# A change to a kernel

A Trainium2 kernel in Tile. Each change is traced through the code before it is run; then its result is given, and at the end why.

## The inputs

From the reference program:

~~~python
kernel_name = 'mk_adj_preln_d2_adj_64_8a1050'
~~~

The reference program's inputs, by name, type and shape:

~~~text
x: float32 [4096, 64]
adj: float32 [4096, 4096]
L0_gnn_weight: float32 [64, 64]
L0_gnn_bias: float32 [64]
L1_gnn_weight: float32 [64, 64]
L1_gnn_bias: float32 [64]
~~~

## The kernel

This version passes the check below. Parts that the changes do not touch are left out, as marked.

~~~python
import math
from contextlib import ExitStack
import numpy as np
import concourse.bass as bass
import concourse.tile as tile
from concourse import mybir
from concourse.masks import make_identity, make_lower_triangular
from concourse._compat import with_exitstack
F32 = mybir.dt.float32
BF16 = mybir.dt.bfloat16
F8 = mybir.dt.float8e4
AF = mybir.ActivationFunctionType
ALU = mybir.AluOpType
AX = mybir.AxisListType
PSUM = bass.MemoryType.PSUM
P = 128
LN_EPS = 1e-5
MIN_NORM = 1e-15
DEG_MIN = 1e-8
MAX_NEIGH = 100.0
CLIP2 = 2.0 * math.atanh(float(np.float32(1.0 - 1e-5)))
HALF_CLIP2 = float(np.float32(CLIP2 / 2.0))
CLIP2 = 2.0 * HALF_CLIP2
U_MIN = 2e-4
U_SLOPE = 2.0 * (2.0 / 3.0 - 8.0 / 15.0 * U_MIN)
Y_MIN = 2.0 ** -24
B_MIN = 1e-7
LN_SHIFT = 34
LN2 = math.log(2.0)
BIG = 128.0
W_SHIFT = 26
I32 = mybir.dt.int32
QR = 1024
CHUNK = 256
CAND = 24
MORE = 8
MAIN = 64
LIST = 104
TAIL = LIST - MAIN
REST = 64
# ... lines 41 to 51 left out
):
    nc = tc.nc
    N, D = x.shape
    NB = N // P
    SB = 4
    SW = SB * P
    NS = NB // SB
    DA = D + 2
    x_v = x.rearrange("(b p) c -> p b c", p=P)
    out_v = out.rearrange("(b p) c -> p b c", p=P)
    const = ctx.enter_context(tc.tile_pool(name="const", bufs=1))
    maskp = ctx.enter_context(tc.tile_pool(name="mask", bufs=1))
    vp = ctx.enter_context(tc.tile_pool(name="vp", bufs=1, space=bass.MemoryType.DRAM))
    nc.scalar.preload_act_table_set("natural_log_exp_and_others")
    ident = const.tile([P, P], F32, name="ident")
    make_identity(nc, ident)
    ones = const.tile([P, P], F32, name="ones")
    nc.vector.memset(ones, 1.0)
    shp_c = const.tile([P, 1], F32, name="shp_c")
    nc.vector.memset(shp_c, 0.5 * LN_SHIFT * LN2)
    shm_c = const.tile([P, 1], F32, name="shm_c")
    nc.vector.memset(shm_c, -0.5 * LN_SHIFT * LN2)
    low_c = const.tile([P, 1], F32, name="low_c")
    nc.vector.memset(low_c, U_SLOPE * U_MIN)
    one_deg = const.tile([P, D + 3], BF16, name="one_deg")
    nc.vector.memset(one_deg, 0.0)
    nc.vector.memset(one_deg[:, D + 2 : D + 3], 1.0)
    ident_b = const.tile([P, P], BF16, name="ident_b")
    nc.vector.tensor_copy(ident_b, ident)
    w0_sb = const.tile([D, D], F32, name="w0_sb")
    nc.scalar.dma_start(out=w0_sb, in_=w0)
    w1_sb = const.tile([D, D], F32, name="w1_sb")
    nc.scalar.dma_start(out=w1_sb, in_=w1)
    b0_sb = const.tile([P, D], F32, name="b0_sb")
    nc.scalar.dma_start(out=b0_sb, in_=b0.partition_broadcast(P))
    b1_sb = const.tile([P, D], F32, name="b1_sb")
    nc.scalar.dma_start(out=b1_sb, in_=b1.partition_broadcast(P))
    def cols(t, n=D):
        return t.unsqueeze(2).to_broadcast([t.shape[0], t.shape[1], n])
    def layernorm_relu(pool, xin, h, sq):
        mean = pool.tile([P, NB], F32, name="ln_mean")
        ve = pool.tile([P, NB], F32, name="ln_ve")
        r = pool.tile([P, NB], F32, name="ln_r")
        t = pool.tile([P, NB], F32, name="ln_t")
# ... lines 96 to 108 left out
    masks = [maskp.tile([P, NB, SW], F8, name=f"mask{s}") for s in range(NS)]
    v_dram = vp.tile([N, D], F32, name="v_dram")
    with ExitStack() as l0:
        keep = l0.enter_context(tc.tile_pool(name="keep", bufs=1))
        hb = keep.tile([P, NB, DA + 1], F32, name="hb")
        lhs = keep.tile([DA, N], F32, name="lhs")
        bv = keep.tile([P, NB], F32, name="bv")
        ab = keep.tile([P, NB], F32, name="ab")
        rb = keep.tile([P, NB], F32, name="rb")
        sg = keep.tile([P, NB], F32, name="sg")
        nsg = keep.tile([P, NB], F32, name="nsg")
        kap = keep.tile([P, NB], F32, name="kap")
        with tc.tile_pool(name="prep", bufs=1) as prep, tc.tile_pool(
            name="prep_ps", bufs=2, space=PSUM
        ) as pps:
            xin = prep.tile([P, NB, D], F32, name="xin")
            nc.sync.dma_start(out=xin, in_=x_v)
            h = prep.tile([P, NB, D], F32, name="h")
            sq = prep.tile([P, NB, D], F32, name="sq")
            x2 = prep.tile([P, NB], F32, name="x2")
# ... lines 129 to 144 left out
            for g in range(NS):
                tp = pps.tile([P, SW], F32, name="tp")
# ... lines 147 to 149 left out
        adjp = l0.enter_context(tc.tile_pool(name="adjp", bufs=4))
        work = l0.enter_context(tc.tile_pool(name="work", bufs=4))
        work3 = l0.enter_context(tc.tile_pool(name="work3", bufs=3))
        work2 = l0.enter_context(tc.tile_pool(name="work2", bufs=2))
        side = l0.enter_context(tc.tile_pool(name="side", bufs=2))
        fin = l0.enter_context(tc.tile_pool(name="fin", bufs=1))
        ps_u = l0.enter_context(tc.tile_pool(name="ps_u", bufs=2, space=PSUM))
        ps_a = l0.enter_context(tc.tile_pool(name="ps_a", bufs=2, space=PSUM))
        ps_g = l0.enter_context(tc.tile_pool(name="ps_g", bufs=2, space=PSUM))
        ps_m = l0.enter_context(tc.tile_pool(name="ps_m", bufs=2, space=PSUM))
        def group(s):
            hb2 = fin.tile([P, SB, DA], F32, name="hb2")
# ... lines 162 to 165 left out
            tp = ps_m.tile([P, SW], F32, name="mi")
            for k in range(SB):
                nc.tensor.transpose(tp[0:DA, bass.ts(k, P)], hb2[:, k, :], ident)
            rhs = side.tile([DA, SW], F32, name="rhs")
            nc.scalar.copy(rhs, tp[0:DA, :])
            sp = ps_m.tile([P, SW], F32, name="mi")
            for k in range(SB):
                dg = fin.tile([P, P], F32, name="dg")
# ... lines 174 to 176 left out
            sgb = side.tile([P, SW], BF16, name="sgb")
            nc.scalar.copy(sgb, sp)
            return {
                "rhs": rhs,
                "sgb": sgb,
                "g": ps_g.tile([P, SW], F32, name="g"),
            }
        def load(s, j):
            a_sb = adjp.tile([P, SB, P], F32, name="a_sb")
            nc.sync.dma_start(
                out=a_sb,
                in_=adj[bass.ts(s, SW), bass.ts(j, P)].rearrange("(b p) f -> p b f", p=P),
            )
            return a_sb
        def distance(t):
            j, gr = t["j"], t["gr"]
            u_ps = ps_u.tile([P, SW], F32, name="u_ps")
# ... lines 194 to 196 left out
            t["u"] = u = work.tile([P, SW], F32, name="u")
            t["q"] = q = work3.tile([P, SW], F32, name="q")
            t["d"] = d = work3.tile([P, SW], F32, name="d")
            t["r"] = r = work.tile([P, SW], F32, name="r")
# ... lines 201 to 207 left out
        def sum_roots(t):
            nc.gpsimd.tensor_tensor(t["u"], t["u"], t["q"], ALU.add)
        def arcsinh(t):
            nc.scalar.activation(t["u"], t["u"], AF.Ln, bias=1.0, scale=2.0)
        def clip(t):
            j, u, q = t["j"], t["u"], t["q"]
            nc.vector.tensor_scalar(
                q, t["gr"]["sgb"], nsg[:, j : j + 1], HALF_CLIP2, ALU.mult, ALU.add
            )
            nc.vector.scalar_tensor_tensor(u, u, CLIP2, q, ALU.min, ALU.max)
        def weigh_edges(t):
            nc.gpsimd.tensor_tensor(t["r"], t["u"], t["r"], ALU.mult)
            nc.gpsimd.tensor_tensor(t["r"], t["r"], t["d"], ALU.add)
        def transpose(t):
            a_ps = ps_a.tile([P, SW], BF16, name="a_ps")
            upper = t["a"].bitcast(BF16)
            for k in range(SB):
                nc.tensor.transpose(a_ps[:, bass.ts(k, P)], upper[:, k, 1 : 2 * P : 2], ident_b)
            nc.scalar.activation(masks[t["s"]][:, t["j"], :], a_ps, AF.Copy, saturate=False)
        def aggregate(t):
            s, j, r = t["s"], t["j"], t["r"]
            at = masks[s][:, j, :]
            g = t["gr"]["g"][0 : DA + 1, :]
            nc.tensor.matmul(g, lhsT=one_deg, rhs=at, start=(j == 0), stop=False)
            nc.vector.tensor_tensor(r, at, r, ALU.mult)
            nc.tensor.matmul(g, lhsT=hb[:, j, :], rhs=r, start=False, stop=(j == NB - 1))
        def finish(s, gr):
            bs = bass.ts(s, SB)
            gs = fin.tile([DA + 1, SW], F32, name="gs")
            nc.scalar.copy(gs, gr["g"][0 : DA + 1, :])
            gp = ps_m.tile([P, SW], F32, name="mi")
# ... lines 239 to 241 left out
            gc = fin.tile([P, SB, DA + 1], F32, name="gc")
            nc.vector.tensor_copy(gc, gpv)
            kd = fin.tile([P, SB], F32, name="kd")
            av = fin.tile([P, SB], F32, name="av")
            dt = fin.tile([P, SB], F32, name="dt")
            tmp = fin.tile([P, SB, D], F32, name="tmp")
# ... lines 248 to 265 left out
            tp = ps_m.tile([P, SW], F32, name="mi")
            for k in range(SB):
                nc.tensor.transpose(tp[0:D, bass.ts(k, P)], tmp[:, k, :], ident)
            at = fin.tile([DA + 1, SW], F32, name="gs")
            nc.scalar.copy(at[0:D, :], tp[0:D, :])
            tr = ps_m.tile([P, SW], F32, name="mi")
# ... lines 272 to 286 left out
        tiles = [(s, j) for s in range(NS) for j in range(NB)]
        live = {}
# ... lines 289 to 311 left out
    l1 = ctx.enter_context(tc.tile_pool(name="l1", bufs=1))
    x1 = l1.tile([P, NB, D], F32, name="x1")
    sup = l1.tile([P, NB, 2 * D], BF16, name="sup")
    sup3 = l1.tile([P, NB, D], BF16, name="sup3")
    tri_f = l1.tile([P, P], F32, name="tri_f")
    make_lower_triangular(nc, tri_f, val=1.0, diag=False)
    nc.vector.scalar_tensor_tensor(tri_f, ident, -BIG, tri_f, ALU.mult, ALU.add)
    before = l1.tile([P, P], BF16, name="before")
    nc.vector.tensor_copy(before, tri_f)
    rest = l1.tile([P, P], BF16, name="rest")
    nc.vector.tensor_scalar(rest, tri_f, -1.0, 1.0, ALU.mult, ALU.add)
    w_c = l1.tile([P, 1], F32, name="w_c")
    nc.vector.memset(w_c, -(BIG + W_SHIFT) * LN2)
    pair = l1.tile([P, D], F32, name="pair")
    nc.vector.tensor_tensor(pair, ident[:, 0:D], ident[:, D : 2 * D], ALU.add)
    rows = l1.tile([P, NB], mybir.dt.int32, name="rows")
    nc.gpsimd.iota(rows, pattern=[[P, NB]], base=0, channel_multiplier=1)
    with tc.tile_pool(name="mid", bufs=1) as mid, tc.tile_pool(name="mid2", bufs=2) as mid2, tc.tile_pool(
        name="mid_ps", bufs=2, space=PSUM
    ) as mps:
        nc.sync.dma_start(out=x1, in_=x_v)
        h = mid.tile([P, NB, D], F32, name="h1")
        sq = mid.tile([P, NB, D], F32, name="sq1")
        vn = mid.tile([P, NB], F32, name="vn")
        th = mid.tile([P, NB], F32, name="th")
        v_all = mid.tile([P, NB, D], F32, name="v_all")
# ... lines 338 to 354 left out
        for g in range(NS):
            bs = bass.ts(g, SB)
            tp = mps.tile([P, SW], F32, name="tp1")
            for k in range(SB):
                nc.tensor.transpose(tp[0:D, bass.ts(k, P)], h[:, g * SB + k, :], ident)
            ht = mid2.tile([D, SW], F32, name="ht")
            nc.scalar.copy(ht, tp[0:D, :])
            sp = mps.tile([P, SB, D], F32, name="sp1")
# ... lines 363 to 366 left out
            res = mid2.tile([P, SB, D], F32, name="res")
# ... lines 368 to 374 left out
    wk = ctx.enter_context(tc.tile_pool(name="wk", bufs=8))
    fk = ctx.enter_context(tc.tile_pool(name="fk", bufs=2))
    def write(s, o_ps, pool):
        bs = bass.ts(s, SB)
        ot = fk.tile([P, SW], F32, name="ot")
        nc.scalar.mul(ot, o_ps, 2.0**W_SHIFT)
        rp = pool.tile([P, SW], F32, name=f"t{s % 4}")
# ... lines 382 to 386 left out
        o_sb = fk.tile([P, SB, D], F32, name="o_sb")
        nc.vector.tensor_tensor(o_sb, rpv, x1[:, bs, :], ALU.add)
        nc.sync.dma_start(out=out_v[:, bs, :], in_=o_sb)
    for half in range(2):
        with tc.tile_pool(name=f"ps_t{half}", bufs=1, space=PSUM) as ps_t, tc.tile_pool(
            name=f"ps_o{half}", bufs=1, space=PSUM
        ) as ps_o:
            groups = range(half * 4, half * 4 + 4)
            t_ps = {s: ps_t.tile([P, SW], F32, name=f"t{s % 4}") for s in groups}
            o_ps = {s: ps_o.tile([P, SW], F32, name=f"o{s % 4}") for s in groups}
            def gather(j, ws):
                for s, w in ws.items():
                    nc.tensor.matmul(
                        o_ps[s], lhsT=sup[:, j, :], rhs=w, start=(j == NB - 1), stop=(j == 0)
                    )
                for s, w in ws.items():
                    nc.tensor.matmul(
                        o_ps[s][0:D, :],
                        lhsT=sup3[:, j, :],
                        rhs=w,
                        start=False,
                        stop=(j == 0),
                        skip_group_check=True,
                    )
            with tc.manual_schedule():
                prev = None
                for j in reversed(range(NB)):
                    for s in groups:
                        nc.tensor.matmul(
# ... lines 416 to 418 left out
                            start=(j == NB - 1),
                            stop=True,
                            skip_group_check=True,
                        )
                    if prev is not None:
                        gather(*prev)
                    ws = {}
                    for s in groups:
                        ws[s] = wk.tile([P, SW], BF16, name="w")
                        nc.scalar.activation(ws[s], t_ps[s], AF.Exp, bias=w_c, scale=-LN2)
                    if j:
                        for s in groups:
                            nc.tensor.matmul(
# ... lines 432 to 435 left out
                                stop=False,
                                skip_group_check=True,
                            )
                    prev = (j, ws)
# ... lines 440 to 453 left out
):
    nc = tc.nc
    N, D = x.shape
    NB = N // P
    SB = 4
    SW = SB * P
    NS = NB // SB
    NQ = N // QR
    QB = QR // P
    NG = P // 16
    BL = NG + 1
    DT = D + 1
    HALF = N // 2
    UC = 512
    UT = HALF // UC
    x_v = x.rearrange("(b p) c -> p b c", p=P)
    out_v = out.rearrange("(b p) c -> p b c", p=P)
    dram = ctx.enter_context(tc.tile_pool(name="dram", bufs=1, space=bass.MemoryType.DRAM))
    tab_d = dram.tile([N, DT], F32, name="tab_d")
    z_d = dram.tile([N, D], F32, name="z_d")
    x1_d = dram.tile([N, D], F32, name="x1_d")
    sup_d = dram.tile([N, 3 * D], BF16, name="sup_d")
    tail_d = [dram.tile([P, 2, TAIL // 2], F32, name=f"tail_d{q}") for q in range(NQ)]
    flag_d = dram.tile([1, 1], I32, name="flag_d")
    def by_rows(t):
        return t.rearrange("(b p) c -> p b c", p=P)
    with ExitStack() as fast:
        const = fast.enter_context(tc.tile_pool(name="const", bufs=1))
        maskp = fast.enter_context(tc.tile_pool(name="mask", bufs=1))
        nc.scalar.preload_act_table_set("natural_log_exp_and_others")
        ident = const.tile([P, P], F32, name="ident")
        make_identity(nc, ident)
        ident_b = const.tile([P, P], BF16, name="ident_b")
        nc.vector.tensor_copy(ident_b, ident)
        shp_c = const.tile([P, 1], F32, name="shp_c")
        nc.vector.memset(shp_c, 0.5 * LN_SHIFT * LN2)
        shm_c = const.tile([P, 1], F32, name="shm_c")
        nc.vector.memset(shm_c, -0.5 * LN_SHIFT * LN2)
        b0_sb = const.tile([P, D], F32, name="b0_sb")
        nc.scalar.dma_start(out=b0_sb, in_=b0.partition_broadcast(P))
        b1_sb = const.tile([P, D], F32, name="b1_sb")
        nc.scalar.dma_start(out=b1_sb, in_=b1.partition_broadcast(P))
        w1_sb = const.tile([D, D], F32, name="w1_sb")
        nc.scalar.dma_start(out=w1_sb, in_=w1)
        w0_sb = const.tile([D + 2, DT], F32, name="w0_sb")
        nc.vector.memset(w0_sb, 0.0)
        nc.scalar.dma_start(out=w0_sb[0:D, 0:D], in_=w0)
        nc.vector.tensor_copy(w0_sb[D : D + 2, D : D + 1], ident[D : D + 2, D : D + 1])
        e_deg = ident[0 : D + 2, D + 1 : D + 2]
        part_i = const.tile([P, 1], I32, name="part_i")
        nc.gpsimd.iota(part_i, pattern=[[0, 1]], base=0, channel_multiplier=1)
        grp_i = const.tile([P, 1], I32, name="grp_i")
        nc.vector.tensor_scalar(grp_i, part_i, 4, None, ALU.logical_shift_right)
        grp = const.tile([P, 1], F32, name="grp")
        nc.vector.tensor_copy(grp, grp_i)
        col8_i = const.tile([P, NG], I32, name="col8_i")
        nc.gpsimd.iota(col8_i, pattern=[[1, NG]], base=0, channel_multiplier=0)
        gm = const.tile([P, NG], F32, name="gm")
        nc.vector.tensor_scalar(gm, col8_i, grp, None, ALU.is_equal)
        pw_i = const.tile([P, 1], I32, name="pw_i")
        nc.vector.tensor_scalar(pw_i, part_i, 15, None, ALU.bitwise_and)
        nc.vector.tensor_scalar(pw_i, pw_i, 135, None, ALU.add)
        nc.vector.tensor_scalar(pw_i, pw_i, 23, None, ALU.logical_shift_left)
        OFF = P - NG
        pk = const.tile([P, 2 * OFF + NG], BF16, name="pk")
        nc.vector.memset(pk, 0.0)
        nc.vector.tensor_scalar(pk[:, OFF : OFF + NG], gm, pw_i.bitcast(F32), None, ALU.mult)
        gmb = const.tile([P, NG], BF16, name="gmb")
        nc.vector.tensor_copy(gmb, gm)
        jl_i = const.tile([1, UC], I32, name="jl_i")
        nc.gpsimd.iota(jl_i, pattern=[[0, UC // CHUNK], [1, CHUNK]], base=0, channel_multiplier=0)
        jl = const.tile([1, UC], BF16, name="jl")
        nc.vector.tensor_copy(jl, jl_i)
        ones_r = const.tile([1, P], BF16, name="ones_r")
        nc.vector.memset(ones_r, 1.0)
        ones_c = const.tile([P, 1], F32, name="ones_c")
        nc.vector.memset(ones_c, 1.0)
        NCH = HALF // CHUNK
        choff_i = const.tile([P, NCH], I32, name="choff_i")
        nc.gpsimd.iota(choff_i, pattern=[[CHUNK, NCH]], base=0, channel_multiplier=0)
        choff = const.tile([P, NCH], F32, name="choff")
        nc.vector.tensor_copy(choff, choff_i)
        cg_i = const.tile([P, 1], I32, name="cg_i")
# ... lines 537 to 539 left out
        c_i = const.tile([P, 1], I32, name="c_i")
# ... lines 541 to 543 left out
        cg = const.tile([P, 1], F32, name="cg")
        nc.vector.tensor_tensor(cg, cg_i, c_i, ALU.add)
        half_i = const.tile([P, 1], I32, name="half_i")
# ... lines 547 to 549 left out
        half = const.tile([P, 1], F32, name="half")
        nc.vector.tensor_copy(half, half_i)
        row16_i = const.tile([P, 16], I32, name="row16_i")
        nc.gpsimd.iota(row16_i, pattern=[[1, 16]], base=1, channel_multiplier=0)
        row16 = const.tile([P, 16], F32, name="row16")
        nc.vector.tensor_copy(row16, row16_i)
        row128_i = const.tile([P, P], I32, name="row128_i")
        nc.gpsimd.iota(row128_i, pattern=[[32, NG], [1, 16]], base=1, channel_multiplier=0)
        row128 = const.tile([P, P], F32, name="row128")
        nc.vector.tensor_copy(row128, row128_i)
        full = const.tile([P, NQ, 6], F32, name="full")
        nc.vector.memset(full, 0.0)
        def cols(t, n=D):
            return t.unsqueeze(2).to_broadcast([t.shape[0], t.shape[1], n])
        def layernorm_relu(pool, xin, h, sq):
            nb = xin.shape[1]
            mean = pool.tile([P, nb], F32, name="ln_mean")
            ve = pool.tile([P, nb], F32, name="ln_ve")
            r = pool.tile([P, nb], F32, name="ln_r")
            t = pool.tile([P, nb], F32, name="ln_t")
            nc.vector.tensor_reduce(mean, xin, AX.X, ALU.add)
            nc.vector.tensor_scalar(mean, mean, 1.0 / D, None, ALU.mult)
            nc.vector.tensor_tensor(h, xin, cols(mean), ALU.subtract)
            nc.scalar.activation(sq, h, AF.Square)
            nc.vector.tensor_reduce(ve, sq, AX.X, ALU.add)
# ... lines 575 to 580 left out
            nc.vector.tensor_tensor(r, r, t, ALU.mult)
            nc.vector.scalar_tensor_tensor(h, h, 0.0, cols(r), ALU.max, ALU.mult)
        masks = [maskp.tile([P, NB, SW], F8, name=f"mask{s}") for s in range(NS)]
        with ExitStack() as l0:
            keep = l0.enter_context(tc.tile_pool(name="keep", bufs=1))
            hp = keep.tile([P, NB, 3, DT], BF16, name="hp")
            bv = keep.tile([P, NB], F32, name="bv")
            kap = keep.tile([P, NB], F32, name="kap")
            adjp = l0.enter_context(tc.tile_pool(name="adjp", bufs=6))
            ps_k = l0.enter_context(tc.tile_pool(name="ps_k", bufs=2, space=PSUM))
            ps_a = l0.enter_context(tc.tile_pool(name="ps_a", bufs=2, space=PSUM))
            ps_s = l0.enter_context(tc.tile_pool(name="ps_s", bufs=1, space=PSUM))
            ps_m = l0.enter_context(tc.tile_pool(name="ps_m", bufs=2, space=PSUM))
            lst = l0.enter_context(tc.tile_pool(name="lst", bufs=1))
            with tc.tile_pool(name="prep", bufs=1) as prep, tc.tile_pool(name="prep2", bufs=1) as prep2:
                xin = prep.tile([P, NB, D], F32, name="xin")
                nc.sync.dma_start(out=xin, in_=x_v)
                tab = prep.tile([P, NB, DT], F32, name="tab")
                sq = prep.tile([P, NB, D], F32, name="sq")
                x2 = prep.tile([P, NB], F32, name="x2")
                ab = prep.tile([P, NB], F32, name="ab")
                sg = prep.tile([P, NB], F32, name="sg")
                h = tab[:, :, 1:DT]
                layernorm_relu(prep, xin, h, sq)
                nc.scalar.activation(sq, h, AF.Square)
                nc.vector.tensor_reduce(x2, sq, AX.X, ALU.add)
# ... lines 607 to 613 left out
                nc.vector.scalar_tensor_tensor(
                    tab[:, :, 0:1], sg.unsqueeze(2), -1.0, ab.unsqueeze(2), ALU.add, ALU.mult
                )
                nc.sync.dma_start(out=by_rows(tab_d), in_=tab)
                for g in range(NS):
                    tp = ps_m.tile([P, SW], F32, name="mi")
                    for k in range(SB):
                        nc.tensor.transpose(tp[0:D, bass.ts(k, P)], h[:, g * SB + k, :], ident)
                    ht = prep2.tile([D, SW], F32, name="ht")
                    nc.scalar.copy(ht, tp[0:D, :])
                    zp = ps_m.tile([P, SB, D], F32, name="mi")
                    for k in range(SB):
                        nc.tensor.matmul(
                            zp[:, k, :], lhsT=ht[:, bass.ts(k, P)], rhs=w0_sb[0:D, 0:D],
                            start=True, stop=True,
                        )
                    nc.scalar.copy(sq[:, bass.ts(g, SB), :], zp)
                nc.sync.dma_start(out=by_rows(z_d), in_=sq)
                for n in range(3):
                    nc.vector.tensor_copy(hp[:, :, n, :], tab)
                    if n < 2:
                        nc.vector.tensor_tensor(tab, tab, hp[:, :, n, :], ALU.subtract)
            gp = l0.enter_context(tc.tile_pool(name="gp", bufs=3))
            blk = l0.enter_context(tc.tile_pool(name="blk", bufs=1))
            blk2 = l0.enter_context(tc.tile_pool(name="blk2", bufs=2))
            mid = l0.enter_context(tc.tile_pool(name="mid", bufs=1))
            dts = []
            for n in range(2):
                t = blk.tile([P, BL, D + 2], F32, name=f"dt{n}")
                nc.vector.memset(t[:, :, D + 1 : D + 2], 1.0)
                dts.append(t)
            quarters = {}
            def load(q, n):
                ct, part = divmod(n, 2)
                if part == 0:
                    key = ps_k.tile([P, UC], F32, name="key")
                    nc.tensor.matmul(key, lhsT=ones_r, rhs=jl, start=True, stop=False)
                    quarters[q]["key"] = key
                key = quarters[q]["key"]
                for c in range(2):
                    for pair in range(2):
                        a_ps = ps_a.tile([P, SB, 2, P], BF16, name="a_ps")
                        for k2 in range(2):
                            rb = part * 4 + pair * 2 + k2
                            a_sb = adjp.tile([P, UC], F32, name="a_sb")
                            lo = c * HALF + ct * UC
                            nc.sync.dma_start(
                                out=a_sb, in_=adj[bass.ts(q * QB + rb, P), lo : lo + UC]
                            )
                            upper = a_sb.bitcast(BF16)[:, 1 : 2 * UC : 2]
                            at = OFF - c * 64 - rb * NG
                            nc.tensor.matmul(
                                key, lhsT=pk[:, at : at + P], rhs=upper, start=False,
                                stop=(part == 1 and c == 1 and pair == 1 and k2 == 1),
                            )
                            for k in range(SB):
                                nc.tensor.transpose(
                                    a_ps[:, k, k2, :], upper[:, bass.ts(k, P)], ident_b
                                )
                        rb = q * QB + part * 4 + pair * 2
                        jb = c * NB // 2 + ct * SB
                        s, o = divmod(rb, SB)
                        nc.scalar.activation(
                            masks[s][:, jb : jb + SB, o * P : (o + 2) * P],
                            a_ps.rearrange("p k b f -> p k (b f)"),
                            AF.Copy,
                            saturate=False,
                        )
            def search(q, n):
# ... lines 683 to 687 left out
                for k in range(UC // CHUNK):
                    ch = ct * (UC // CHUNK) + k
                    src = key[:, bass.ts(k, CHUNK)]
                    nxt = lst.tile([P, CHUNK], F32, name="rest")
# ... lines 692 to 699 left out
            NCAND = NCH * CAND
            def lists(q):
# ... lines 702 to 705 left out
                k2 = lst.tile([P, NCAND + 3 * MORE], F32, name="k2")
                joff = lst.tile([P, NCH, CAND], F32, name="joff")
                ci = lst.tile([P, NCAND], I32, name="ci")
                e = lst.tile([P, NCAND], I32, name="e")
                p = lst.tile([P, NCAND], I32, name="p")
                kk = lst.tile([P, NCAND], F32, name="kk")
# ... lines 712 to 734 left out
                el = lst.tile([P, LIST], F32, name="el")
# ... lines 736 to 746 left out
                tl = lst.tile([P, 2, TAIL // 2], F32, name="tl")
# ... lines 748 to 751 left out
                HP = 64 + QB
                t2 = lst.tile([HP, NG * TAIL], F32, name="t2")
                nc.vector.memset(t2, 0.0)
                tv = tail_d[q].rearrange("(c b g) e t -> e c b g t", c=2, g=NG)
                for n in range(2):
                    for c in range(2):
                        half_t = NG * TAIL // 2
                        nc.sync.dma_start(
                            out=t2[n * 64 : n * 64 + QB, c * half_t : (c + 1) * half_t].rearrange(
                                "b (g t) -> b g t", g=NG
                            ),
                            in_=tv[n, c],
                        )
                tm = lst.tile([HP, REST], F32, name="tm")
# ... lines 766 to 775 left out
                lt = ps_m.tile([64, P + HP], F32, name="mi")
                nc.tensor.transpose(lt[:, 0:P], el[:, 0:MAIN], ident)
                nc.tensor.transpose(lt[:, P : P + HP], tm, ident[0:HP, 0:HP])
                li = blk2.tile([P, 64 + QB], I32, name="li")
                idx = blk2.tile([P, 64 + QB], I32, name="idx")
                row = blk2.tile([P, 64 + QB], F32, name="row")
                for n in range(2):
                    r64 = slice(n * 64, n * 64 + 64)
                    nc.vector.tensor_copy(li[r64, 0:64], lt[:, r64])
                    nc.vector.tensor_copy(
                        li[r64, 64 : 64 + QB], lt[:, P + n * 64 : P + n * 64 + QB]
                    )
                hi = lst.tile([P, 64 + QB], I32, name="hi")
# ... lines 789 to 796 left out
                )
                nc.vector.tensor_copy(row, li)
                quarters[q]["idx"] = idx
                quarters[q]["row"] = row
            def gather(t):
                q, rb = t["q"], t["rb"]
                idx = quarters[q]["idx"]
                g = t["g"] = gp.tile([P, BL, DT], F32, name="g")
                for b in range(BL):
                    k = rb * NG + b if b < NG else 64 + rb
                    nc.gpsimd.indirect_dma_start(
                        out=g[:, b, :],
                        out_offset=None,
                        in_=tab_d,
                        in_offset=bass.IndirectOffsetOnAxis(ap=idx[:, k : k + 1], axis=0),
                    )
            def onehots(t):
                q, rb = t["q"], t["rb"]
                R = q * QB + rb
                row = quarters[q]["row"]
                rm = t["rm"] = blk2.tile([P, 2, NG, 16], F32, name="rm")
                rt = t["rt"] = blk2.tile([P, 2, P], F32, name="rt")
                nc.vector.tensor_tensor(
                    rm[:, 1],
                    cols(row[:, bass.ts(rb, NG)], 16),
                    row16.unsqueeze(1).to_broadcast([P, NG, 16]),
                    ALU.is_equal,
                )
                nc.vector.tensor_scalar(
                    rt[:, 1, :], row128, row[:, 64 + rb : 65 + rb], None, ALU.is_equal
                )
                mp = ps_m.tile([P, 2, P], F32, name="mi")
                nc.tensor.transpose(mp[:, 0, :], rm[:, 1].rearrange("p a b -> p (a b)"), ident)
                nc.tensor.transpose(mp[:, 1, :], rt[:, 1, :], ident)
                mt = blk.tile([P, 2, P], BF16, name="mt")
                nc.scalar.copy(mt, mp)
                sa = t["sa"] = ps_s.tile([P, NG, D], F32, name="sa")
                sb = t["sb"] = ps_s.tile([P, NG + DT], F32, name="sb")
                for n in range(3):
                    hx = blk2.tile([P, NG, DT], BF16, name="hx")
                    nc.vector.tensor_tensor(
                        hx,
                        hp[:, R, n, :].unsqueeze(1).to_broadcast([P, NG, DT]),
                        cols(gmb, DT),
                        ALU.mult,
                    )
                    st = {"start": n == 0, "stop": n == 2, "skip_group_check": True}
                    nc.tensor.matmul(sa, lhsT=mt[:, 0, :], rhs=hx[:, :, 1:DT], **st)
                    nc.tensor.matmul(sb[:, 0:NG], lhsT=mt[:, 0, :], rhs=hx[:, :, 0], **st)
                for n in range(3):
                    st = {"start": n == 0, "stop": n == 2, "skip_group_check": True}
                    nc.tensor.matmul(sb[:, NG:], lhsT=mt[:, 1, :], rhs=hp[:, R, n, :], **st)
            def differ(t):
                g, sa, sb = t["g"], t["sa"], t["sb"]
                d = t["d"] = dts[t["n"] % 2]
                nc.vector.tensor_tensor(d[:, 0:NG, 0:D], g[:, 0:NG, 1:DT], sa, ALU.subtract)
                nc.vector.tensor_tensor(
                    d[:, NG, 0:D], g[:, NG, 1:DT], sb[:, BL:], ALU.subtract
                )
                w = t["w"] = blk2.tile([P, BL], F32, name="w")
                nc.vector.tensor_tensor(w, g[:, :, 0], sb[:, 0:BL], ALU.mult)
                rj = t["rj"] = blk2.tile([P, BL], F32, name="rj")
                nc.vector.scalar_tensor_tensor(
                    rj, g[:, :, 0], -1.0, g[:, :, 0], ALU.mult, ALU.max
                )
                s = t["s"] = blk.tile([P, BL, D], F32, name="s")
                nc.scalar.activation(s, d[:, :, 0:D], AF.Square)
            def weigh(t, stage):
                d, w = t["d"], t["w"]
                if stage == 0:
                    d2 = d[:, :, D]
                    nc.vector.tensor_reduce(d2, t["s"], AX.X, ALU.add)
                    t["u"] = u = blk2.tile([P, BL], F32, name="u")
                    t["q_"] = qq = blk2.tile([P, BL], F32, name="qq")
                    t["r"] = blk2.tile([P, BL], F32, name="r")
                    t["dd"] = dd = blk2.tile([P, BL], F32, name="dd")
                    t["s2"] = s2 = blk2.tile([P, BL], F32, name="s2")
# ... lines 874 to 887 left out
                else:
                    u, s2, r, dd, rm, rt = (t[k] for k in ("u", "s2", "r", "dd", "rm", "rt"))
                    nc.vector.tensor_scalar(s2, s2, -HALF_CLIP2, CLIP2, ALU.mult, ALU.add)
                    nc.vector.scalar_tensor_tensor(u, u, CLIP2, s2, ALU.min, ALU.max)
# ... lines 892 to 894 left out
                    nc.vector.tensor_tensor(
                        rm[:, 0], rm[:, 1], cols(r[:, 0:NG], 16), ALU.mult
                    )
                    nc.vector.tensor_scalar(
                        rt[:, 0, :], rt[:, 1, :], r[:, NG:BL], None, ALU.mult
                    )
            def aggregate(t):
                d, rm, rt = t["d"], t["rm"], t["rt"]
                gp_ = ps_m.tile([P, 2, P], F32, name="mi")
                ag = gp_[0 : D + 2]
                nc.tensor.matmul(
                    ag, lhsT=d[:, NG, :], rhs=rt, start=True, stop=True, skip_group_check=True
                )
                for b in range(NG):
                    nc.tensor.matmul(
                        ag[:, :, b * 16 : b * 16 + 16], lhsT=d[:, b, :], rhs=rm[:, :, b, :],
                        start=False, stop=True, skip_group_check=True,
                    )
                t["gs"] = gs = blk.tile([D + 2, 2, P], F32, name="gs")
                nc.scalar.copy(gs, ag)
            def transform(t):
                gs = t["gs"]
                yp = ps_m.tile([P, D + 2], F32, name="mi")
                nc.tensor.matmul(
                    yp[:, 0:DT], lhsT=gs[:, 0, :], rhs=w0_sb, start=True, stop=True
                )
                nc.tensor.matmul(
                    yp[:, DT : D + 2], lhsT=gs[:, 1, :], rhs=e_deg, start=True, stop=True,
                    skip_group_check=True,
                )
                q = t["q"]
                if "y" not in quarters[q]:
                    quarters[q]["y"] = mid.tile([P, QB, D + 2], F32, name="y")
                nc.vector.tensor_copy(quarters[q]["y"][:, t["rb"], :], yp)
            def middle(q):
                bs = bass.ts(q, QB)
                y = quarters[q]["y"]
                z = mid.tile([P, QB, D], F32, name="z")
                nc.sync.dma_start(out=z, in_=by_rows(z_d)[:, bs, :])
                xq = mid.tile([P, QB, D], F32, name="xq")
                nc.sync.dma_start(out=xq, in_=x_v[:, bs, :])
                kd = mid.tile([P, QB], F32, name="kd")
                ka = mid.tile([P, QB], F32, name="ka")
                vn = mid.tile([P, QB], F32, name="vn")
                th = mid.tile([P, QB], F32, name="th")
                sq = mid.tile([P, QB, D], F32, name="sqm")
                v = y[:, :, 0:D]
                nc.vector.tensor_scalar(
                    kd.unsqueeze(2), y[:, :, D + 1 : D + 2], DEG_MIN, None, ALU.max
                )
                nc.vector.reciprocal(kd, kd)
                nc.vector.tensor_tensor(kd, kd, kap[:, bs], ALU.mult)
                nc.vector.tensor_tensor(ka, kd, bv[:, bs], ALU.mult)
                nc.vector.tensor_tensor(
                    kd.unsqueeze(2), kd.unsqueeze(2), y[:, :, D : D + 1], ALU.mult
                )
                nc.vector.tensor_tensor(v, v, cols(ka), ALU.mult)
                nc.vector.tensor_tensor(z, z, cols(kd), ALU.mult)
                nc.vector.tensor_tensor(v, v, z, ALU.subtract)
                nc.vector.tensor_tensor(
                    v, v, b0_sb.unsqueeze(1).to_broadcast([P, QB, D]), ALU.add
                )
                nc.scalar.activation(sq, v, AF.Square)
# ... lines 958 to 962 left out
                nc.vector.tensor_tensor(th, th, vn, ALU.mult)
                nc.vector.tensor_tensor(v, v, cols(th), ALU.mult)
                nc.vector.tensor_tensor(xq, xq, v, ALU.add)
                h = z
                sup = mid.tile([P, QB, 3 * D], BF16, name="supq")
                layernorm_relu(mid, xq, h, sq)
                for g in range(QB // SB):
                    gs = bass.ts(g, SB)
                    tp = ps_m.tile([P, SW], F32, name="mi")
                    for k in range(SB):
                        nc.tensor.transpose(tp[0:D, bass.ts(k, P)], h[:, g * SB + k, :], ident)
                    ht = mid.tile([D, SW], F32, name="ht1")
                    nc.scalar.copy(ht, tp[0:D, :])
                    sp = ps_m.tile([P, SB, D], F32, name="mi")
                    for k in range(SB):
                        nc.tensor.matmul(
                            sp[:, k, :], lhsT=ht[:, bass.ts(k, P)], rhs=w1_sb, start=True, stop=True
                        )
                    res = sq[:, gs, :]
                    nc.vector.tensor_copy(res, sp)
                    for n in range(3):
                        part = sup[:, gs, n * D : n * D + D]
                        nc.vector.tensor_copy(part, res)
                        if n < 2:
                            nc.vector.tensor_tensor(res, res, part, ALU.subtract)
                nc.vector.tensor_tensor(
                    xq, xq, b1_sb.unsqueeze(1).to_broadcast([P, QB, D]), ALU.add
                )
                nc.sync.dma_start(out=by_rows(sup_d)[:, bs, :], in_=sup)
                nc.sync.dma_start(out=by_rows(x1_d)[:, bs, :], in_=xq)
            def begin(q):
                quarters[q] = {"cand": lst.tile([P, NCH, CAND], F32, name="cand")}
            share = [[0], [1], [2, 3], [4], [5], [6, 7], [], []]
            order = [(q, rb) for q in reversed(range(NQ)) for rb in range(QB)]
            with tc.manual_schedule():
                begin(NQ - 1)
# ... lines 999 to 1001 left out
                lists(NQ - 1)
                live = {}
                for n in range(len(order) + 2):
                    new, old, done = None, live.get(n - 1), live.get(n - 2)
                    if n < len(order):
                        q, rb = order[n]
                        new = live[n] = {"q": q, "rb": rb, "n": n}
                        gather(new)
                        nxt = share[rb] if q else []
                        if q and rb == 0:
                            begin(q - 1)
                    else:
                        nxt = []
                    if done:
# ... lines 1016 to 1021 left out
                    if old:
                        weigh(old, 1)
                    if new:
                        onehots(new)
                    for k in nxt[1:]:
                        load(q - 1, k)
                        search(q - 1, k)
                    if old:
                        weigh(old, 2)
                        aggregate(old)
                    if new:
                        differ(new)
                        if q and rb == 6:
                            lists(q - 1)
                    if done:
                        live.pop(n - 2)
                        if done["rb"] == QB - 1:
                            middle(done["q"])
            fm = mid.tile([P, 1], F32, name="fm")
            nc.vector.tensor_reduce(fm, full, AX.XY, ALU.max)
            nc.vector.tensor_scalar(fm, fm, 1.0, None, ALU.is_ge)
            fp = ps_m.tile([P, 1], F32, name="mi")
            nc.tensor.matmul(fp[0:1, :], lhsT=fm, rhs=ones_c, start=True, stop=True)
            fi = mid.tile([1, 1], I32, name="fi")
            nc.vector.tensor_copy(fi, fp[0:1, :])
            nc.sync.dma_start(out=flag_d, in_=fi)
        l1b = fast.enter_context(tc.tile_pool(name="l1b", bufs=1))
        tri_f = l1b.tile([P, P], F32, name="tri_f")
        make_lower_triangular(nc, tri_f, val=1.0, diag=False)
        nc.vector.scalar_tensor_tensor(tri_f, ident, -BIG, tri_f, ALU.mult, ALU.add)
        before = l1b.tile([P, P], BF16, name="before")
        nc.vector.tensor_copy(before, tri_f)
        rest = l1b.tile([P, P], BF16, name="rest_b")
        nc.vector.tensor_scalar(rest, tri_f, -1.0, 1.0, ALU.mult, ALU.add)
        w_c = l1b.tile([P, 1], F32, name="w_c")
        nc.vector.memset(w_c, -(BIG + W_SHIFT) * LN2)
        pair = l1b.tile([P, D], F32, name="pair")
        nc.vector.tensor_tensor(pair, ident[:, 0:D], ident[:, D : 2 * D], ALU.add)
        x1 = l1b.tile([P, NB, D], F32, name="x1")
        nc.sync.dma_start(out=x1, in_=by_rows(x1_d))
        sup = [l1b.tile([P, QB, 3 * D], BF16, name=f"sup{q}") for q in range(NQ)]
        for q in reversed(range(NQ)):
            nc.sync.dma_start(out=sup[q], in_=by_rows(sup_d)[:, bass.ts(q, QB), :])
        wk = fast.enter_context(tc.tile_pool(name="wk", bufs=8))
        fk = fast.enter_context(tc.tile_pool(name="fk", bufs=2))
        def write(s, o_ps, pool):
            bs = bass.ts(s, SB)
            ot = fk.tile([P, SW], F32, name="ot")
            nc.scalar.mul(ot, o_ps, 2.0**W_SHIFT)
            rp = pool.tile([P, SW], F32, name=f"t{s % 4}")
# ... lines 1072 to 1076 left out
            o_sb = fk.tile([P, SB, D], F32, name="o_sb")
            nc.vector.tensor_tensor(o_sb, rpv, x1[:, bs, :], ALU.add)
            nc.sync.dma_start(out=out_v[:, bs, :], in_=o_sb)
        for hf in range(2):
            with tc.tile_pool(name=f"ps_t{hf}", bufs=1, space=PSUM) as ps_t, tc.tile_pool(
                name=f"ps_o{hf}", bufs=1, space=PSUM
            ) as ps_o:
                groups = range(hf * 4, hf * 4 + 4)
                t_ps = {s: ps_t.tile([P, SW], F32, name=f"t{s % 4}") for s in groups}
                o_ps = {s: ps_o.tile([P, SW], F32, name=f"o{s % 4}") for s in groups}
# ... lines 1087 to 1100 left out
                with tc.manual_schedule():
                    prev = None
                    for j in reversed(range(NB)):
# ... lines 1104 to 1115 left out
                        for s in groups:
                            ws[s] = wk.tile([P, SW], BF16, name="w")
# ... lines 1118 to 1135 left out
_INS = ["x", "adj", "L0_gnn_weight", "L0_gnn_bias", "L1_gnn_weight", "L1_gnn_bias"]
def kernel(**inputs):
# ... lines 1138 to 1141 left out
    for name in _INS:
        a = np.ascontiguousarray(inputs[name])
        arrays[f"in_{name}"] = a
        args.append(
            nc.dram_tensor(f"in_{name}", a.shape, mybir.dt.from_np(a.dtype), kind="ExternalInput").ap()
        )
    args.append(nc.dram_tensor("out_0", (4096, 64), F32, kind="ExternalOutput").ap())
# ... lines 1149 to 1153 left out
~~~

## The check

Each version is built for the chip and then run in the instruction-level simulator with its race detector on. The run must end, and the outputs must be finite and agree with the reference within bounds. A version can fail by a data race, a semaphore race, a deadlock, NaN or inf, wrong values, a read of memory that it has not written, or a refusal by the build. The simulator fills memory that was never written with NaN and refuses most reads of bytes that still belong to an earlier tile. Tile gives a tile its slot at its first write; tiles of one tag take their slots in the order in which the code first writes them, while other ready work may be reordered; a deadlock over slots is found when the kernel is built.

## Change 1, to the kernel above

~~~diff
--- before.py
+++ after.py
@@ -470,6 +470,7 @@
     out_v = out.rearrange("(b p) c -> p b c", p=P)
     dram = ctx.enter_context(tc.tile_pool(name="dram", bufs=1, space=bass.MemoryType.DRAM))
     tab_d = dram.tile([N, DT], F32, name="tab_d")
+    hp_d = dram.tile([N, 3 * DT], BF16, name="hp_d")
     z_d = dram.tile([N, D], F32, name="z_d")
     x1_d = dram.tile([N, D], F32, name="x1_d")
     sup_d = dram.tile([N, 3 * D], BF16, name="sup_d")
@@ -518,8 +519,6 @@
         pk = const.tile([P, 2 * OFF + NG], BF16, name="pk")
         nc.vector.memset(pk, 0.0)
         nc.vector.tensor_scalar(pk[:, OFF : OFF + NG], gm, pw_i.bitcast(F32), None, ALU.mult)
-        gmb = const.tile([P, NG], BF16, name="gmb")
-        nc.vector.tensor_copy(gmb, gm)
         jl_i = const.tile([1, UC], I32, name="jl_i")
         nc.gpsimd.iota(jl_i, pattern=[[0, UC // CHUNK], [1, CHUNK]], base=0, channel_multiplier=0)
         jl = const.tile([1, UC], BF16, name="jl")
@@ -583,7 +582,6 @@
         masks = [maskp.tile([P, NB, SW], F8, name=f"mask{s}") for s in range(NS)]
         with ExitStack() as l0:
             keep = l0.enter_context(tc.tile_pool(name="keep", bufs=1))
-            hp = keep.tile([P, NB, 3, DT], BF16, name="hp")
             bv = keep.tile([P, NB], F32, name="bv")
             kap = keep.tile([P, NB], F32, name="kap")
             adjp = l0.enter_context(tc.tile_pool(name="adjp", bufs=6))
@@ -629,14 +627,21 @@
                         )
                     nc.scalar.copy(sq[:, bass.ts(g, SB), :], zp)
                 nc.sync.dma_start(out=by_rows(z_d), in_=sq)
+                hp = prep.tile([P, NB, 3, DT], BF16, name="hp")
                 for n in range(3):
                     nc.vector.tensor_copy(hp[:, :, n, :], tab)
                     if n < 2:
                         nc.vector.tensor_tensor(tab, tab, hp[:, :, n, :], ALU.subtract)
+                nc.sync.dma_start(out=by_rows(hp_d), in_=hp.rearrange("p b n c -> p b (n c)"))
             gp = l0.enter_context(tc.tile_pool(name="gp", bufs=3))
             blk = l0.enter_context(tc.tile_pool(name="blk", bufs=1))
             blk2 = l0.enter_context(tc.tile_pool(name="blk2", bufs=2))
             mid = l0.enter_context(tc.tile_pool(name="mid", bufs=1))
+            hxs = []
+            for n in range(2):
+                t = blk.tile([P, NG, 3, DT], BF16, name=f"hx{n}")
+                nc.vector.memset(t, 0.0)
+                hxs.append(t)
             dts = []
             for n in range(2):
                 t = blk.tile([P, BL, D + 2], F32, name=f"dt{n}")
@@ -810,6 +815,17 @@
                         in_=tab_d,
                         in_offset=bass.IndirectOffsetOnAxis(ap=idx[:, k : k + 1], axis=0),
                     )
+            def fetch(t):
+                R = t["q"] * QB + t["rb"]
+                hx = t["hx"] = hxs[t["n"] % 2]
+                for b in range(NG):
+                    r16 = slice(b * 16, b * 16 + 16)
+                    nc.sync.dma_start(
+                        out=hx[r16, b],
+                        in_=hp_d[R * P + b * 16 : R * P + b * 16 + 16, :],
+                    )
+                hr = t["hr"] = blk2.tile([P, 3, DT], BF16, name="hr")
+                nc.sync.dma_start(out=hr, in_=hp_d[bass.ts(R, P), :])
             def onehots(t):
                 q, rb = t["q"], t["rb"]
                 R = q * QB + rb
@@ -830,22 +846,16 @@
                 nc.tensor.transpose(mp[:, 1, :], rt[:, 1, :], ident)
                 mt = blk.tile([P, 2, P], BF16, name="mt")
                 nc.scalar.copy(mt, mp)
+                hx, hr = t["hx"], t["hr"]
                 sa = t["sa"] = ps_s.tile([P, NG, D], F32, name="sa")
                 sb = t["sb"] = ps_s.tile([P, NG + DT], F32, name="sb")
                 for n in range(3):
-                    hx = blk2.tile([P, NG, DT], BF16, name="hx")
-                    nc.vector.tensor_tensor(
-                        hx,
-                        hp[:, R, n, :].unsqueeze(1).to_broadcast([P, NG, DT]),
-                        cols(gmb, DT),
-                        ALU.mult,
-                    )
                     st = {"start": n == 0, "stop": n == 2, "skip_group_check": True}
-                    nc.tensor.matmul(sa, lhsT=mt[:, 0, :], rhs=hx[:, :, 1:DT], **st)
-                    nc.tensor.matmul(sb[:, 0:NG], lhsT=mt[:, 0, :], rhs=hx[:, :, 0], **st)
+                    nc.tensor.matmul(sa, lhsT=mt[:, 0, :], rhs=hx[:, :, n, 1:DT], **st)
+                    nc.tensor.matmul(sb[:, 0:NG], lhsT=mt[:, 0, :], rhs=hx[:, :, n, 0], **st)
                 for n in range(3):
                     st = {"start": n == 0, "stop": n == 2, "skip_group_check": True}
-                    nc.tensor.matmul(sb[:, NG:], lhsT=mt[:, 1, :], rhs=hp[:, R, n, :], **st)
+                    nc.tensor.matmul(sb[:, NG:], lhsT=mt[:, 1, :], rhs=hr[:, n, :], **st)
             def differ(t):
                 g, sa, sb = t["g"], t["sa"], t["sb"]
                 d = t["d"] = dts[t["n"] % 2]
@@ -994,7 +1004,7 @@
                 quarters[q] = {"cand": lst.tile([P, NCH, CAND], F32, name="cand")}
             share = [[0], [1], [2, 3], [4], [5], [6, 7], [], []]
             order = [(q, rb) for q in reversed(range(NQ)) for rb in range(QB)]
-            with tc.manual_schedule():
+            if True:
                 begin(NQ - 1)
                 for n in range(8):
                     load(NQ - 1, n)
@@ -1005,8 +1015,14 @@
                     new, old, done = None, live.get(n - 1), live.get(n - 2)
                     if n < len(order):
                         q, rb = order[n]
-                        new = live[n] = {"q": q, "rb": rb, "n": n}
+                        if n == 0:
+                            live[0] = {"q": q, "rb": rb, "n": 0}
+                            fetch(live[0])
+                        new = live[n]
                         gather(new)
+                        if n + 1 < len(order):
+                            live[n + 1] = dict(zip(("q", "rb"), order[n + 1]), n=n + 1)
+                            fetch(live[n + 1])
                         nxt = share[rb] if q else []
                         if q and rb == 0:
                             begin(q - 1)
~~~

### Trace

1. The diff, hunk by hunk.
   - `hp_d` is a new DRAM tile [4096, 195] BF16.
   - `gmb` leaves `const`.
   - `hp` leaves `keep`.
   - `hp` returns inside `prep` and is stored to `hp_d`. Two zeroed persistent tiles `hx0`, `hx1` [128, 8, 3, 65] BF16 join `blk`.
   - `fetch` is new: eight DMAs of 16 partitions into `hx`, and one into `hr` (tag `hr`, `blk2`).
   - `onehots` drops its Vector multiplies and reads `hx[:, :, n, ...]` and `hr[:, n, :]`.
   - `with tc.manual_schedule():` becomes `if True:`.
   - The loop creates `live[n+1]` early and calls `fetch` one step ahead.

2. Names. The printed readers of `gmb` and `hp` are the three-trip split and `onehots`, both altered. Parts of `layernorm_relu`, `search`, `lists`, `middle` and `weigh` are left out, and nothing is assumed of them. `hp` in `prep` is written before its store. `R` in `onehots` is merely unused now.

3. Store to `hp_d`. With NB = 32 and DT = 65, `by_rows(hp_d)` is [128, 32, 195], and `hp.rearrange("p b n c -> p b (n c)")` is also [128, 32, 195]. Row R*128+p then holds hi, mid, low for block R, partition p. The third copy (n = 2) comes before the DMA in code, and the DMA reads all of `hp`, so Tile makes it wait for all three. Is the `prep` space reused too soon by `hx0`? The pool's release depends on every accessor, the store included, so the memset waits for it.

4. Space. `hp` is 32*3*65*2 = 12480 B per partition, moved from `keep` to `prep`, so the peak during `prep` does not grow. Later, 2*3120 B of `hx` and 2*390 B of `hr` replace 2*1040 B of the old `hx` plus the 12480 B. The later sum falls. No PSUM tag changes: `key` 2, `a_ps` 2, `sa` 1, `sb` 1, `mi` 2, which makes eight banks.

5. Contents of `hx`. The old product put `hp[p, R, n, :]` at column block b only where p // 16 == b, and zero elsewhere. `fetch` writes `hx[b*16 : b*16+16, b]` from rows R*128+b*16 onward. For b = 0 that is partitions 0-15, for b = 3 partitions 48-63, for b = 7 partitions 112-127. The off-diagonal blocks keep the zeros of `nc.vector.memset(t, 0.0)`. Each reuse overwrites the same diagonal blocks, so no stale block is left. Every byte read has been written.

6. Are the DMA operands legal? `out=hx[r16, b]` is [16, 3, 65], while the source slice is [16, 195]. Element counts agree at 3120, each partition's run is contiguous on both sides, and the dtypes are equal, so no cast is asked of an SP-issued DMA. `hr` is [128, 3, 65] against [128, 195]. The ranks differ, whereas other printed DMAs match ranks. The Trainium skill mentions DMAs whose two sides split dims differently, though there between DRAM tensors. Whether the builder insists on equal shapes is not shown. This stays open as a risk of refusal.

7. Matmul operands. `hx[:, :, n, 1:DT]` is [128, 8, 64] with steps 195 and 1, filling `sa` [128, 8, 64], 512 fp32, one bank. `hx[:, :, n, 0]` is [128, 8] with step 195. Partitions come from dim 0. BF16 offsets are multiples of two bytes. `hr[:, n, :]` is [128, 65] for `sb[:, 8:73]`. All legal.

8. Loop bookkeeping. n = 0: `live[0]` is created and fetched, then gathered; `live[1]` is fetched. n = 1: `new = live[1]`, and `live[2]` is fetched into `hx0`. A middle trip n = 10 fetches 11 into `hx1`. At n = 31, `n + 1 < len(order)` is 32 < 32, false, so nothing is fetched. n = 32, 33: `new` is None and `live.get` finds 31 and 30. The early entry n+1 is never taken as `old` or `done`.

9. Reuse of `hx` and `hr`. `fetch(n+1)` overwrites the buffer last read in `onehots(n-1)`, which stands earlier in the code. Tile tracks that write after read and makes the DMA wait for the matmuls. `hr` has two slots, holding n and n+1; the slot for n+1 came from n-1, whose readers are all earlier. The reads of `hp_d` follow its tracked write.

10. Without `manual_schedule`, can slots deadlock? Tags are still first written in code order. The earliest pending instruction needs only slots whose holders' accessors stand before it. `cand` (one slot): quarter q-1 is first written in `search(q-1, 1)`, after `lists(q)`. `y`: the next quarter's first write is one trip after `middle`. `idx` and `row`: two slots, quarters q and q-1. `sa`, `sb`: `differ(n-1)` precedes `onehots(n)`. `key`: two slots in code order. No cycle appears on printed lines.

11. Can freed scheduling break the accumulations? `sb` carries two groups in one bank, `sb[:, 0:NG]` and `sb[:, NG:]`, each with `start` at n == 0. The Trainium skill's PSUM page says a second `first_mm` clears the bits of the whole bank across the written quadrants, so a `start` landing inside the other group would lose partial sums. In code order the first group finishes before the second starts. Tile gives two TensorE instructions on one bank queue order, and the skill states that PSUM writes land in issue order. Whether that queue order always equals code order for disjoint columns is less certain: `hr` and `hx` arrive separately, and an early `hr` could tempt a reorder. The bank-level dependency makes the code order likely. `yp` holds two single-matmul groups; clearing bits leaves data, so either order is safe. `ag` overlaps its first matmul, so that order is tracked.

12. Weighing. Values, zeros, buffer reuse and slots all close. Remaining risks rank as follows: a refusal over unequal DMA ranks (step 6), then wrong values from `sb` reordering (step 11). Neither is established. The riskiest new access is the DMA into `hx[r16, b]`, closed by the memset of the persistent tile and the tracked matmul reads of trip n-1. The forecast is a pass.

Verdict before the run: it passes the check (chance of passing: 66 in 100).

### Result

The version passed the check. It also gave the right result on a Trainium2 chip.

## Why change 1 passed

A near version failed with a data race:

~~~text
PsumBankConflict: PSUM bank conflict (core 0): PE WRITE(sa_1131) and the earlier PE WRITE(sa_1131) both use PSUM bank 4, partitions 0-31, and nothing orders them: the earlier instruction is PE instruction #1212 and engine PE is only synchronized with PE instructions through #1193. PSUM collision: two Tensor Engine matmuls from different row tiles (stationary operands at SBUF partitions 0 and 32, tiling mode 32x128) write the same PSUM bank quadrant (partitions 0-127 and 0-127) without ordering. The PE array runs different row tiles of one tiling mode concurrently; on trn2 this is NRT error 1004 (PSUM_COLLISION) at 4 or more fp32 columns per matmul and silently wrong sums at 1-2 columns.
[cut]
~~~

From that version to this one (the hunks that bear on the fault; 6 others are left out):

~~~diff
--- before.py
+++ after.py
@@ -630,12 +628,19 @@
                     nc.scalar.copy(sq[:, bass.ts(g, SB), :], zp)
                 nc.sync.dma_start(out=by_rows(z_d), in_=sq)
+                hp = prep.tile([P, NB, 3, DT], BF16, name="hp")
                 for n in range(3):
                     nc.vector.tensor_copy(hp[:, :, n, :], tab)
                     if n < 2:
                         nc.vector.tensor_tensor(tab, tab, hp[:, :, n, :], ALU.subtract)
+                nc.sync.dma_start(out=by_rows(hp_d), in_=hp.rearrange("p b n c -> p b (n c)"))
             gp = l0.enter_context(tc.tile_pool(name="gp", bufs=3))
             blk = l0.enter_context(tc.tile_pool(name="blk", bufs=1))
             blk2 = l0.enter_context(tc.tile_pool(name="blk2", bufs=2))
             mid = l0.enter_context(tc.tile_pool(name="mid", bufs=1))
+            hxs = []
+            for n in range(2):
+                t = blk.tile([P, NG, 3, DT], BF16, name=f"hx{n}")
+                nc.vector.memset(t, 0.0)
+                hxs.append(t)
             dts = []
             for n in range(2):
@@ -811,51 +816,54 @@
                         in_offset=bass.IndirectOffsetOnAxis(ap=idx[:, k : k + 1], axis=0),
                     )
+            def fetch(t):
+                R = t["q"] * QB + t["rb"]
+                hx = t["hx"] = hxs[t["n"] % 2]
+                for b in range(NG):
+                    r16 = slice(b * 16, b * 16 + 16)
+                    nc.sync.dma_start(
+                        out=hx[r16, b],
+                        in_=hp_d[R * P + b * 16 : R * P + b * 16 + 16, :],
+                    )
+                hr = t["hr"] = blk2.tile([P, 3, DT], BF16, name="hr")
+                nc.sync.dma_start(out=hr, in_=hp_d[bass.ts(R, P), :])
             def onehots(t):
                 q, rb = t["q"], t["rb"]
                 R = q * QB + rb
                 row = quarters[q]["row"]
-                rm = t["rm"] = blk2.tile([P, 2, 2, NG // 2, 32], F32, name="rm")
+                rm = t["rm"] = blk2.tile([P, 2, NG, 16], F32, name="rm")
                 rt = t["rt"] = blk2.tile([P, 2, P], F32, name="rt")
-                rv = row[:, bass.ts(rb, NG)].rearrange("p (k e) -> p e k", e=2)
-                for e in range(2):
-                    nc.vector.tensor_tensor(
-                        rm[:, e, 1],
-                        cols(rv[:, e, :], 32),
-                        row32[:, e, :].unsqueeze(1).to_broadcast([P, NG // 2, 32]),
-                        ALU.is_equal,
-                    )
+                nc.vector.tensor_tensor(
+                    rm[:, 1],
+                    cols(row[:, bass.ts(rb, NG)], 16),
+                    row16.unsqueeze(1).to_broadcast([P, NG, 16]),
+                    ALU.is_equal,
+                )
                 nc.vector.tensor_scalar(
                     rt[:, 1, :], row128, row[:, 64 + rb : 65 + rb], None, ALU.is_equal
                 )
-                mp = ps_m.tile([P, 3, P], F32, name="mi")
-                for e in range(2):
-                    nc.tensor.transpose(
-                        mp[:, e, :], rm[:, e, 1].rearrange("p a b -> p (a b)"), ident
-                    )
-                nc.tensor.transpose(mp[:, 2, :], rt[:, 1, :], ident)
-                mt = blk2.tile([P, 3, P], BF16, name="mt")
+                mp = ps_m.tile([P, 2, P], F32, name="mi")
+                nc.tensor.transpose(mp[:, 0, :], rm[:, 1].rearrange("p a b -> p (a b)"), ident)
+                nc.tensor.transpose(mp[:, 1, :], rt[:, 1, :], ident)
+                mt = blk.tile([P, 2, P], BF16, name="mt")
                 nc.scalar.copy(mt, mp)
-                sa = t["sa"] = ps_s.tile([P, 5, DT], F32, name="sa")
-                sb = t["sb"] = ps_s.tile([P, BL - 5, DT], F32, name="sb")
-                for b in range(BL):
-                    to = sa[:, b, :] if b < 5 else sb[:, b - 5, :]
-                    for n in range(3):
-                        st = {"start": n == 0, "stop": n == 2, "skip_group_check": True}
-                        if b < NG:
-                            r32 = slice(b // 2 * 32, b // 2 * 32 + 32)
-                            nc.tensor.matmul(
-                                to, lhsT=mt[r32, b % 2, :], rhs=hp[r32, R, n, :], **st
-                            )
-                        else:
-                            nc.tensor.matmul(to, lhsT=mt[:, 2, :], rhs=hp[:, R, n, :], **st)
+                hx, hr = t["hx"], t["hr"]
+                sa = t["sa"] = ps_s.tile([P, NG, D], F32, name="sa")
+                sb = t["sb"] = ps_s.tile([P, NG + DT], F32, name="sb")
+                for n in range(3):
+                    st = {"start": n == 0, "stop": n == 2, "skip_group_check": True}
+                    nc.tensor.matmul(sa, lhsT=mt[:, 0, :], rhs=hx[:, :, n, 1:DT], **st)
+                    nc.tensor.matmul(sb[:, 0:NG], lhsT=mt[:, 0, :], rhs=hx[:, :, n, 0], **st)
+                for n in range(3):
+                    st = {"start": n == 0, "stop": n == 2, "skip_group_check": True}
+                    nc.tensor.matmul(sb[:, NG:], lhsT=mt[:, 1, :], rhs=hr[:, n, :], **st)
             def differ(t):
                 g, sa, sb = t["g"], t["sa"], t["sb"]
                 d = t["d"] = dts[t["n"] % 2]
+                nc.vector.tensor_tensor(d[:, 0:NG, 0:D], g[:, 0:NG, 1:DT], sa, ALU.subtract)
+                nc.vector.tensor_tensor(
+                    d[:, NG, 0:D], g[:, NG, 1:DT], sb[:, BL:], ALU.subtract
+                )
                 w = t["w"] = blk2.tile([P, BL], F32, name="w")
-                for sl, ps in ((slice(0, 5), sa), (slice(5, BL), sb)):
-                    nc.vector.tensor_tensor(
-                        d[:, sl, 0:D], g[:, sl, 1:DT], ps[:, :, 1:DT], ALU.subtract
-                    )
-                    nc.vector.tensor_tensor(w[:, sl], g[:, sl, 0], ps[:, :, 0], ALU.mult)
+                nc.vector.tensor_tensor(w, g[:, :, 0], sb[:, 0:BL], ALU.mult)
                 rj = t["rj"] = blk2.tile([P, BL], F32, name="rj")
                 nc.vector.scalar_tensor_tensor(
~~~

The easiest place to break was the accumulation into `sa`. The near version contracted 32 partitions at a time: `lhsT=mt[r32, b % 2, :], rhs=hp[r32, R, n, :]`, with `r32 = slice(b // 2 * 32, b // 2 * 32 + 32)`. Blocks 0 and 1 start at partition 0, blocks 2 and 3 at partition 32, and all with `b < 5` write `sa`. The message names two `sa_1131` writes in bank 4, stationary operands at partitions 0 and 32, nothing ordering them. The pair is likely block 1's last and block 2's first matmul.

The rule is in the message and on the PSUM page of the Trainium skill: different row tiles may not write one bank × quadrant at once, and software must keep them apart. Disjoint columns do not help.

This version contracts all 128 partitions: `lhsT=mt[:, 0, :], rhs=hx[:, :, n, 1:DT]`. Every matmul into `sa` and `sb` then uses the whole row extent, so no two row tiles exist. The block selection lies in zeros instead: `nc.vector.memset(t, 0.0)`, after which `fetch` writes only `hx[r16, b]`. The kernel before the change also used all 128 partitions, with `gmb` as the mask. The printed hunks between the versions do not show the scheduling line, and six hunks are left out, so whether that line differs is not shown; the message's fault lies in the row tiles.

The trace in hindsight. The forecast was right, but on incomplete reasons. Step 5 shows that the zeros reproduce the mask, and step 7 that the operands span dim 0; no step asks whether matmuls come from different row tiles, the fault of the near version. Step 11 relies on queue order without that condition.

Step 8 is false where it says "n = 32, 33: `new` is None and `live.get` finds 31 and 30": at n = 33, `live.get(32)` is None and `live.get(31)` gives `done`.

The pass settles step 6: the build takes [128, 3, 65] against [128, 195]. For step 11, the values came out right as scheduled; other orders were not run. Step 10 rests partly on left-out lines of `search`, `lists` and the loop.

To carry over. When matmuls into one PSUM bank × quadrant are recut by partition range, check the start partitions of their stationary operands: in one tiling mode, slices at 0 and 32 are different row tiles and collide unless ordered, while a full 128-partition contraction over a zero-masked operand avoids it.
